# A change to a kernel

A Trainium2 kernel in Tile for eight cores. Each change is traced through the code before it is run; then its result is given, and at the end why.

## The inputs

From the reference program:

~~~python
kernel_name = 'mk_hybrid_d1_jaxref_r8_67dea5'
~~~

The reference program's inputs, by name, type and shape, before any split over the cores:

~~~text
L0_attn_a_x: bfloat16 [8, 512, 128]
L0_attn_a_Wi: bfloat16 [128, 512]
L0_attn_a_bi: bfloat16 [512]
L0_attn_a_Wx: bfloat16 [256, 384]
L0_attn_a_bx: bfloat16 [384]
L0_attn_a_Wdt: bfloat16 [64, 256]
L0_attn_a_bdt: bfloat16 [256]
L0_attn_a_A_log: bfloat16 [256, 64]
L0_attn_a_Dp: bfloat16 [256]
L0_attn_a_Wo: bfloat16 [256, 128]
L0_attn_a_bo: bfloat16 [128]
L0_attn_a_gamma: bfloat16 [128]
L0_attn_a_beta: bfloat16 [128]
L0_attn_b_Lambda_re: bfloat16 [64]
L0_attn_b_Lambda_im: bfloat16 [64]
L0_attn_b_B: bfloat16 [64, 128, 2]
L0_attn_b_C: bfloat16 [128, 64, 2]
L0_attn_b_D: bfloat16 [128]
L0_attn_b_log_step: bfloat16 [64, 1]
L0_ffn_Wg: bfloat16 [128, 8]
L0_ffn_W1: bfloat16 [8, 128, 256]
L0_ffn_W2: bfloat16 [8, 128, 256]
L0_ffn_W3: bfloat16 [8, 256, 128]
~~~

## The kernel

This version passes the check below.

~~~python
import math
import concourse.bass as bass
import concourse.tile as tile
from concourse import mybir
BF = mybir.dt.bfloat16
FP16 = mybir.dt.float16
F32 = mybir.dt.float32
I32 = mybir.dt.int32
ALU = mybir.AluOpType
ACT = mybir.ActivationFunctionType
L, D, DI, NS = 512, 128, 256, 64
NCH, CT = 4, 128
CHUNKS = ((0, 128), (128, 128), (256, 128), (384, 128))
SEG = 129
NAA = 4
UE = 16 * SEG
NE, HID = 8, 256
TWO_PI = 2.0 * math.pi
MAGIC = 12582912.0
def input_shard_spec():
    return {"L0_attn_a_x": (("core_a", "core_b", "hbm"), None, None)}
def kernel(tc, ins, outs):
    nc = tc.nc
    V, S, P, T, SY = nc.vector, nc.scalar, nc.gpsimd, nc.tensor, nc.sync
    g = {k[3:]: v for k, v in ins.items()}
    out = outs[0]
    from contextlib import ExitStack
    with ExitStack() as es, nc.allow_non_contiguous_dma(reason="small parameter loads"):
        cst = es.enter_context(tc.tile_pool(name="cst", bufs=1))
        big = es.enter_context(tc.tile_pool(name="big", bufs=2))
        dr = es.enter_context(tc.tile_pool(name="dr", bufs=1, space=bass.MemoryType.DRAM))
        psY = es.enter_context(tc.tile_pool(name="psY", bufs=2, space=bass.MemoryType.PSUM))
        psM = es.enter_context(tc.tile_pool(name="psM", bufs=6, space=bass.MemoryType.PSUM))
        def ct(shape, dt, name):
            return cst.tile(shape, dt, name=name)
        def mm_ps(shape=None, dt=F32):
            return psM.tile(shape or [128, 512], dt, name="psm")
        man = es.enter_context(tc.manual_schedule(engines={mybir.EngineType.Activation, mybir.EngineType.DVE,
                                                           mybir.EngineType.Pool, mybir.EngineType.PE, mybir.EngineType.SP}))
        x_sb = ct([128, NCH, D], BF, "x_sb")
        xr = g["attn_a_x"][0].rearrange("(c p) d -> p c d", p=128)
        wi = ct([128, 4 * 128], BF, "wi")
        wx = ct([128, 2, 384], BF, "wx")
        wdt = ct([64, DI], BF, "wdt")
        bi = ct([128, 4], BF, "bi")
        bx = ct([128, 3], BF, "bx")
        bxB = ct([64, 1], BF, "bxB")
        bdt = ct([128, 2], BF, "bdt")
        bdt2 = ct([128, 4], BF, "bdt2")
        dp = ct([128, 2], BF, "dp")
        alog = ct([128, 2, NS], BF, "alog")
        lp = ct([128, 3], BF, "lp")
        wo = ct([128, 2, D], BF, "wo")
        borow = ct([1, D], BF, "borow")
        gam = ct([128, D], BF, "gam")
        bet = ct([128, D], BF, "bet")
        dvec = ct([128, 1], BF, "dvec")
        w1 = ct([128, NE, HID], BF, "w1")
        w2 = ct([128, NE, HID], BF, "w2")
        w3 = ct([128, NE, 2, D], BF, "w3")
        wg = ct([128, NE], BF, "wg")
        bsb = ct([128, 2 * D], BF, "bsb")
        csb = ct([128, 2 * NS], BF, "csb")
        wof = ct([128, 2, D], F32, "wof")
        borf = ct([1, D], F32, "borf")
        onesf = ct([1, 128], F32, "onesf")
        def colvec(eng, t, src):
            eng.dma_start(out=t[:], in_=src[:].rearrange("(k p) -> p k", p=128))
        SY.dma_start(out=x_sb[:, 0:1, :], in_=xr[:, 0:1, :])
        S.dma_start(out=wi[:], in_=g["attn_a_Wi"][:, :])
        S.dma_start(out=wx[:], in_=g["attn_a_Wx"][:, :].rearrange("(k p) n -> p k n", p=128))
        colvec(SY, bi, g["attn_a_bi"])
        SY.dma_start(out=wdt[:], in_=g["attn_a_Wdt"][:, :])
        colvec(SY, bx, g["attn_a_bx"])
        colvec(SY, bdt, g["attn_a_bdt"])
        SY.dma_start(out=bxB[:], in_=g["attn_a_bx"][64:128].unsqueeze(1))
        for half in range(2):
            SY.dma_start(out=bdt2[64 * half:64 * half + 64, :], in_=g["attn_a_bdt"][:].rearrange("(b p) -> p b", p=64))
        SY.dma_start(out=x_sb[:, 1:4, :], in_=xr[:, 1:4, :])
        SY.dma_start(out=bet[:], in_=g["attn_a_beta"][:].unsqueeze(0).broadcast_to([128, D]))
        def tabs(name):
            S.preload_act_table_set(name)
        EXPT, SILU, SPLUS = "natural_log_exp_and_others", "silu_and_others", "softplus"
        ident = ct([128, 128], FP16, "ident")
        identf = ct([128, 128], F32, "identf")
        ones_f = ct([128, 128], BF, "ones_f")
        a_f = ct([128, 2, NS], F32, "a_f")
        DG0 = 32
        alog2 = ct([128, 4, NS], BF, "alog2")
        dgA = ct([128, 4, NS - DG0, 64], FP16, "dgA")
        dd = ct([128, 4, L], FP16, "dd")
        ident2 = ct([128, 64], FP16, "ident2")
        wdt2 = ct([64, 4, 2, 64], BF, "wdt2")
        V.memset(ones_f[:], 1.0)
        P.dma_start(out=alog[:], in_=g["attn_a_A_log"][:, :].rearrange("(h p) n -> p h n", p=128))
        P.affine_select(out=identf[:], in_=ones_f[:], pattern=[[-1, 128]], base=0, channel_multiplier=1,
                        compare_op=ALU.is_equal, fill=0.0)
        for half in range(2):
            P.dma_start(out=alog2[64 * half:64 * half + 64], in_=g["attn_a_A_log"][:, :].rearrange("(b p) n -> p b n", p=64))
        P.tensor_copy(out=ident[:], in_=identf[:])
        P.tensor_tensor(out=ident2[:], in0=ident[:, 0:64], in1=ident[:, 64:128], op=ALU.add)
        AAs = [ct([128, UE], F32, f"AA{i}") for i in range(NAA)]
        for a_ in AAs:
            P.memset(a_[:].rearrange("p (n t) -> p n t", t=SEG)[:, :, 0:1], 0.0)
        def sm(name, w=1):
            return ct([128, w], F32, "s5_" + name)
        lre, step, th, rho = sm("lre"), sm("step"), sm("th"), sm("rho")
        cs = sm("cs", 2)
        rrs = [sm("rr0"), sm("rr1")]
        xn = ct([128, NCH, D], F32, "xn")
        xb = ct([128, NCH, D], F32, "xb")
        delta = ct([128, 2, L], F32, "delta")
        u = ct([128, 2, L], F32, "u")
        g1 = ct([128, 2, L], F32, "g1")
        g2 = ct([128, 2, L], F32, "g2")
        bdram = dr.tile([NS, L], F32, name="bdram")
        outc = ct([128, NCH, D], BF, "outc")
        cy = ct([128, 2, NS], F32, "cy")
        xp = es.enter_context(tc.tile_pool(name="xp", bufs=3, reuse_waits="tile"))
        pro_es = ExitStack()
        pro = pro_es.enter_context(tc.tile_pool(name="pro", bufs=1))
        def pt(shape, dt, name):
            return pro.tile(shape, dt, name=name)
        mvs = pt([128, NCH, 2], F32, "mv")
        xnh = pt([128, L], FP16, "xnh")
        xnl = pt([128, L], FP16, "xnl")
        xs = pt([128, 2, L], F32, "xs")
        xsh = pt([128, 2, L], FP16, "xsh")
        xsl = pt([128, 2, L], FP16, "xsl")
        sres = pt([128, 2, L], F32, "sres")
        cf = pt([128, 2, L], F32, "cf")
        dB = pt([64, L], FP16, "dB")
        Bh = pt([64, CT], FP16, "Bh")
        Bl = pt([64, CT], FP16, "Bl")
        Bf = pt([64, L], F32, "Bf")
        eps = ct([128, 1], F32, "eps")
        V.memset(eps[:], 1e-5)
        def rstd(var, n):
            lv = xp.tile([128, n], F32, name=f"lv{n}")
            r = xp.tile([128, n], F32, name=f"rs{n}")
            S.activation(out=lv[:], in_=var, func=ACT.Ln, bias=eps[:])
            S.activation(out=r[:], in_=lv[:], func=ACT.Exp, scale=-0.5)
            return r
        def drain(*gs):
            for g_ in gs:
                for _ in g_:
                    pass
        def diag_build():
            a_2 = pt([128, 4, NS - DG0], F32, "a_2")
            a_hi = pt([128, 4, NS - DG0], FP16, "a_hi")
            a_s = pt([128, 4, NS - DG0], F32, "a_s")
            S.activation(out=a_2[:], in_=alog2[:, :, DG0:NS], func=ACT.Exp)
            yield
            P.tensor_scalar(out=a_2[:], in0=a_2[:], scalar1=-1.0, scalar2=-60000.0, op0=ALU.mult, op1=ALU.max)
            P.tensor_copy(out=a_hi[:], in_=a_2[:])
            P.tensor_copy(out=a_s[0:64], in_=a_hi[0:64])
            P.tensor_tensor(out=a_s[64:128], in0=a_2[64:128], in1=a_hi[64:128], op=ALU.subtract)
            yield
            W = 8
            for j in range(0, NS - DG0, W):
                for b in range(4):
                    P.tensor_tensor(out=dgA[:, b, j:j + W, :], in0=ident2[:].unsqueeze(1).broadcast_to([128, W, 64]),
                                    in1=a_s[:, b, j:j + W].unsqueeze(2).broadcast_to([128, W, 64]), op=ALU.mult)
                    if b % 2 == 1:
                        yield
        def p_inproj(blk, t0, n):
            ps = mm_ps([128, n])
            T.matmul(ps[:], wi[:, blk * 128:(blk + 1) * 128], xnh[:, t0:t0 + n], start=True, stop=False)
            T.matmul(ps[:], wi[:, blk * 128:(blk + 1) * 128], xnl[:, t0:t0 + n], start=False, stop=True)
            return ps
        def xdbl(lo, hi, t0, n):
            ps = mm_ps([128, n])
            i = 0
            for t_ in (xsh, xsl):
                for k in range(2):
                    T.matmul(ps[:hi - lo], wx[:, k, lo:hi], t_[:, k, t0:t0 + n], start=(i == 0), stop=(i == 3))
                    i += 1
            return ps
        def front(c0, n, extra_silu):
            t0, n_ = 128 * c0, 128 * n
            ts = slice(t0, t0 + n_)
            st = pt([128, n, 6], F32, f"st{c0}")
            for c in range(n):
                V.bn_stats(out=st[:, c, :], in_=x_sb[:, c0 + c, :])
            for c in range(n):
                V.bn_aggr(out=mvs[:, c0 + c, :], in_=st[:, c, :])
            r = rstd(mvs[:, c0:c0 + n, 1], n)
            if extra_silu:
                yield
                yield
            else:
                S.activation(out=a_f[:], in_=alog[:], func=ACT.Exp)
                tabs(SILU)
            psT = mm_ps([128, n_])
            for c in range(n):
                V.tensor_scalar(out=xn[:, c0 + c, :], in0=x_sb[:, c0 + c, :], scalar1=mvs[:, c0 + c, 0:1], scalar2=r[:, c:c + 1],
                                op0=ALU.subtract, op1=ALU.mult)
                T.transpose(psT[:, c * 128:(c + 1) * 128], xn[:, c0 + c, :], identf[:])
            yield
            if extra_silu:
                S.activation(out=xnh[:, ts], in_=psT[:], func=ACT.Copy)
                yield
            else:
                V.tensor_copy(out=xnh[:, ts], in_=psT[:])
            V.tensor_tensor(out=xnl[:, ts], in0=psT[:], in1=xnh[:, ts], op=ALU.subtract)
            pss = [p_inproj(blk, t0, n_) for blk in range(2)]
            if not extra_silu:
                V.tensor_copy(out=wdt2[:], in_=wdt[:].rearrange("p (b m) -> p b m", b=4).unsqueeze(2).broadcast_to([64, 4, 2, 64]))
            yield
            if extra_silu:
                tabs(SILU)
            for blk in range(2):
                S.activation(out=xs[:, blk, ts], in_=pss[blk][:], func=ACT.Silu, bias=bi[:, blk:blk + 1])
            if extra_silu:
                for blk in range(2):
                    ps = p_inproj(2 + blk, 0, L)
                    S.activation(out=sres[:, blk, :], in_=ps[:], func=ACT.Silu, bias=bi[:, 2 + blk:3 + blk])
                for j in range(2):
                    S.activation(out=cs[:, j:j + 1], in_=rrs[j][:], func=ACT.Sin)
                tabs(EXPT)
            else:
                tabs(SPLUS)
            yield
            for blk in range(2):
                V.tensor_copy(out=xsh[:, blk, ts], in_=xs[:, blk, ts])
            for blk in range(2):
                V.tensor_tensor(out=xsl[:, blk, ts], in0=xs[:, blk, ts], in1=xsh[:, blk, ts], op=ALU.subtract)
            psd = xdbl(0, 64, t0, n_)
            psb = xdbl(64, 128, t0, n_)
            yield
            V.tensor_scalar(out=dB[:, ts], in0=psd[0:64, :], scalar1=bx[0:64, 0:1], scalar2=None, op0=ALU.add)
            S.activation(out=Bf[:, ts], in_=psb[0:64, :], func=ACT.Identity, bias=bxB[:])
            if not extra_silu:
                V.tensor_copy(out=Bh[:], in_=Bf[:, ts])
                V.tensor_tensor(out=Bl[:], in0=Bf[:, ts], in1=Bh[:], op=ALU.subtract)
            SY.dma_start(out=bdram[:, ts], in_=Bf[:, ts])
            psx = []
            for h in range(2):
                ps = mm_ps([128, n_])
                T.matmul(ps[:], wdt[:, h * 128:(h + 1) * 128], dB[:, ts], start=True, stop=True)
                psx.append(ps)
            if extra_silu:
                tabs(SPLUS)
            for h in range(2):
                S.activation(out=delta[:, h, ts], in_=psx[h][:], func=ACT.Softplus, bias=bdt[:, h:h + 1])
            for b in range(4):
                ps = mm_ps([128, n_])
                T.matmul(ps[:], wdt2[:, b].rearrange("p r m -> p (r m)"), dB[:, ts], start=True, stop=True)
                S.activation(out=dd[:, b, ts], in_=ps[:], func=ACT.Softplus, bias=bdt2[:, b:b + 1])
            tabs(EXPT)
            yield
            if extra_silu:
                yield
            for h in range(2):
                V.tensor_tensor(out=u[:, h, ts], in0=delta[:, h, ts], in1=xs[:, h, ts], op=ALU.mult)
        def late_loads():
            colvec(SY, dp, g["attn_a_Dp"])
            for half in range(2):
                ps_ = slice(64 * half, 64 * half + 64)
                SY.dma_start(out=lp[ps_, 0:1], in_=g["attn_b_Lambda_re"][:].unsqueeze(1))
                SY.dma_start(out=lp[ps_, 1:2], in_=g["attn_b_Lambda_im"][:].unsqueeze(1))
                SY.dma_start(out=lp[ps_, 2:3], in_=g["attn_b_log_step"][:, :])
            SY.dma_start(out=gam[:], in_=g["attn_a_gamma"][:].unsqueeze(0).broadcast_to([128, D]))
            SY.dma_start(out=dvec[:], in_=g["attn_b_D"][:].unsqueeze(1))
            SY.dma_start(out=borow[:], in_=g["attn_a_bo"][:].unsqueeze(0))
            SY.dma_start(out=wo[:], in_=g["attn_a_Wo"][:, :].rearrange("(k p) n -> p k n", p=128))
            for half in range(2):
                ps_ = slice(64 * half, 64 * half + 64)
                SY.dma_start(out=bsb[ps_, :], in_=g["attn_b_B"][:, :, :].rearrange("p h r -> p (h r)"))
            SY.dma_start(out=csb[:], in_=g["attn_b_C"][:, :, :].rearrange("h p r -> h (p r)"))
            SY.dma_start(out=wg[:], in_=g["ffn_Wg"][:, :])
        def w_loads():
            SY.dma_start(out=w1[:], in_=g["ffn_W1"][:, :, :].rearrange("e c h -> c e h"))
            SY.dma_start(out=w2[:], in_=g["ffn_W2"][:, :, :].rearrange("e c h -> c e h"))
            SY.dma_start(out=w3[:], in_=g["ffn_W3"][:, :, :].rearrange("e (b p) c -> p e b c", p=128))
        def angles():
            P.tensor_scalar(out=lre[:], in0=lp[:, 0:1], scalar1=-1e-4, scalar2=None, op0=ALU.min)
            S.activation(out=step[:], in_=lp[:, 2:3], func=ACT.Exp)
            yield
            S.activation(out=rho[:], in_=lre[:], func=ACT.Exp, scale=step[:])
            P.tensor_tensor(out=th[:], in0=lp[:, 1:2], in1=step[:], op=ALU.mult)
            for j, off in ((0, 0.25), (1, 0.0)):
                kk, rr = sm(f"kk{j}"), rrs[j]
                P.tensor_scalar(out=kk[:], in0=th[:], scalar1=1.0 / TWO_PI, scalar2=off, op0=ALU.mult, op1=ALU.add)
                P.tensor_scalar(out=kk[:], in0=kk[:], scalar1=MAGIC, scalar2=None, op0=ALU.add)
                P.tensor_scalar(out=kk[:], in0=kk[:], scalar1=-MAGIC, scalar2=None, op0=ALU.add)
                P.tensor_scalar(out=rr[:], in0=th[:], scalar1=off * TWO_PI, scalar2=None, op0=ALU.add)
                P.tensor_scalar(out=kk[:], in0=kk[:], scalar1=-TWO_PI, scalar2=None, op0=ALU.mult)
                P.tensor_tensor(out=rr[:], in0=rr[:], in1=kk[:], op=ALU.add)
                P.tensor_scalar(out=rr[:], in0=rr[:], scalar1=3.1415925, scalar2=-3.1415925, op0=ALU.min, op1=ALU.max)
        def late_prologue():
            for h in range(2):
                ps = xdbl(128 + 128 * h, 256 + 128 * h, 0, L)
                yield
                S.activation(out=cf[:, h, :], in_=ps[:], func=ACT.Identity, bias=bx[:, 1 + h:2 + h])
            yield
            for h in range(2):
                P.tensor_tensor(out=g1[:, h, :], in0=cf[:, h, :], in1=sres[:, h, :], op=ALU.mult)
                yield
            for h in range(2):
                V.scalar_tensor_tensor(out=g2[:, h, :], in0=xs[:, h, :], scalar=dp[:, h:h + 1], in1=sres[:, h, :],
                                       op0=ALU.mult, op1=ALU.mult)
                yield
            P.tensor_tensor(out=xb[:], in0=x_sb[:], in1=bet[:].unsqueeze(1).broadcast_to([128, NCH, D]), op=ALU.add)
            P.tensor_copy(out=wof[:], in_=wo[:])
            P.tensor_copy(out=borf[:], in_=borow[:])
            P.memset(onesf[:], 1.0)
        ubs, hhs, bosd, ypd, X = {}, {}, {}, {}, {}
        units = []
        for ci, (t0, n_) in enumerate(CHUNKS):
            nq = UE // (n_ + 1)
            for q in range(NS // nq):
                for h in range(2):
                    units.append((ci, t0, n_, nq, q * nq, h))
        NU = len(units)
        first_of = {}
        for i, x_ in enumerate(units):
            first_of.setdefault(x_[0], i)
        def v3(t, n_):
            return t[:].rearrange("p (n t) -> p n t", t=SEG)
        def bos_load(qi):
            ci, t0, n_, nq, n0, h = units[qi]
            t = big.tile([128, nq, n_], F32, name="bos")
            SY.dma_start(out=t[:], in_=bdram[n0:n0 + nq, t0:t0 + n_].unsqueeze(0).broadcast_to([128, nq, n_]))
            bosd[ci, n0] = t
        def halfrange(s):
            qi, p = s // 2, s % 2
            nq = units[qi][3]
            return qi, p, range(p * nq // 2, (p + 1) * nq // 2)
        def exps(s):
            if s >= 2 * NU:
                return
            qi, p, jr = halfrange(s)
            ci, t0, n_, nq, n0, h = units[qi]
            AA = AAs[qi % NAA]
            if n0 >= (DG0 if ci == 0 else 48) and s != 15:
                for j in range(jr[0], jr[-1] + 1, 4):
                    pe = mm_ps([128, 4, CT])
                    for m in range(4):
                        for s2 in range(2):
                            T.matmul(pe[64 * s2:64 * s2 + 64, m, :], dgA[:, 2 * h + s2, n0 - DG0 + j + m, :], dd[:, 2 * h + s2, t0:t0 + n_],
                                     start=True, stop=True)
                    S.activation(out=v3(AA, n_)[:, j:j + 4, 1:SEG], in_=pe[:], func=ACT.Exp)
                return
            for j in jr:
                S.activation(out=v3(AA, n_)[:, j, 1:SEG], in_=delta[:, h, t0:t0 + n_], func=ACT.Exp, scale=a_f[:, h, n0 + j:n0 + j + 1])
        bps = []
        def bcast_first():
            for j in range(4):
                ps = mm_ps([128, 4, 128])
                for m in range(4):
                    n = 4 * j + m
                    T.matmul(ps[:, m, :], ident[0:64, n:n + 1].broadcast_to([64, 128]), Bh[:], start=True, stop=False)
                    T.matmul(ps[:, m, :], ident[0:64, n:n + 1].broadcast_to([64, 128]), Bl[:], start=False, stop=True)
                bps.append(ps)
        def ubm(s):
            if s >= 2 * NU:
                return
            qi, p, jr = halfrange(s)
            ci, t0, n_, nq, n0, h = units[qi]
            if p == 0:
                ubs[qi] = big.tile([128, UE], F32, name="ub")
            ub = ubs[qi]
            uu = u[:, h, t0:t0 + n_].unsqueeze(1)
            a, b = jr[0], jr[-1] + 1
            if qi < 2:
                for j in range(2 * p, 2 * p + 2):
                    V.tensor_tensor(out=v3(ub, n_)[:, 4 * j:4 * j + 4, 1:SEG], in0=bps[j][:], in1=uu.broadcast_to([128, 4, n_]), op=ALU.mult)
            else:
                (V if qi < 3 else P).tensor_tensor(out=v3(ub, n_)[:, a:b, 1:SEG], in0=bosd[ci, n0][:, a:b, :], in1=uu.broadcast_to([128, b - a, n_]), op=ALU.mult)
            if p == 0:
                if ci > 0:
                    P.tensor_copy(out=v3(ub, n_)[:, :, 0], in_=cy[:, h, n0:n0 + nq])
                else:
                    (V if qi < 4 else P).memset(v3(ub, n_)[:, :, 0:1], 0.0)
        def scan(s, part=0, parts=1):
            qi, p, jr = halfrange(s)
            ci, t0, n_, nq, n0, h = units[qi]
            if p == 0 and part == 0:
                hhs[qi] = big.tile([128, UE], F32, name="hh")
            hh = hhs[qi]
            w = UE // 2 // parts
            sl = slice(p * UE // 2 + part * w, p * UE // 2 + (part + 1) * w)
            V.tensor_tensor_scan(out=hh[:, sl], data0=AAs[qi % NAA][:, sl], data1=ubs[qi][:, sl], initial=0.0, op0=ALU.mult, op1=ALU.add)
        def ymm(s, part=0, parts=1):
            if s < 0:
                return
            qi, p, jr = halfrange(s)
            ci, t0, n_, nq, n0, h = units[qi]
            hh = hhs[qi]
            a, b = jr[0], jr[-1] + 1
            k_ = len(jr) // parts
            jr = jr[part * k_:(part + 1) * k_]
            first = first_of[ci] == qi and p == 0 and part == 0
            last = p == 1 and (qi + 1 == NU or units[qi + 1][0] != ci)
            if first:
                yp = psY.tile([128, 2, 128], F32, name="yp")
                for k in range(n_ // 128):
                    ypd[t0 // 128 + k] = (yp, 128 * k)
            ypt = ypd[t0 // 128][0]
            if ci < NCH - 1 and p == 1 and part == parts - 1:
                P.tensor_copy(out=cy[:, h, n0:n0 + nq], in_=v3(hh, n_)[:, :, n_])
            for n in jr:
                T.matmul(ypt[:, h, 0:n_], identf[:], v3(hh, n_)[:, n, 1:SEG], start=(first and n == 0), stop=(last and n == nq - 1))
        def s5_consts(G):
            COS = ct([128, L], F32, "COS")
            SIN = ct([128, L], F32, "SIN")
            dgD = ct([128, 128], F32, "dgD")
            rho_t = ct([128, CT], F32, "rho_t")
            bbT = ct([128, 2, 128], F32, "bbT")
            ccT = ct([128, 2, 128], F32, "ccT")
            X["s5"] = (COS, SIN, bbT, ccT, dgD, rho_t)
            G.memset(COS[:, 0:1], 1.0)
            G.memset(SIN[:, 0:1], 0.0)
            cc = ct([128, 10, 2], F32, "s5_cc")
            G.tensor_copy(out=cc[:, 0, :], in_=cs[:])
            tq = ct([128, 2, 256], F32, "s5t")
            t3 = ct([128, 2], F32, "s5s")
            n_ = 1
            for k in range(9):
                ck, sk = cc[:, k, 0:1], cc[:, k, 1:2]
                S.activation(out=tq[:, 0, :n_], in_=SIN[:, :n_], func=ACT.Copy, scale=sk)
                S.activation(out=tq[:, 1, :n_], in_=COS[:, :n_], func=ACT.Copy, scale=sk)
                V.tensor_tensor(out=t3[:], in0=cc[:, k, :], in1=sk.broadcast_to([128, 2]), op=ALU.mult)
                yield
                V.scalar_tensor_tensor(out=COS[:, n_:2 * n_], in0=COS[:, :n_], scalar=ck, in1=tq[:, 0, :n_], op0=ALU.mult, op1=ALU.subtract)
                V.scalar_tensor_tensor(out=SIN[:, n_:2 * n_], in0=SIN[:, :n_], scalar=ck, in1=tq[:, 1, :n_], op0=ALU.mult, op1=ALU.add)
                V.scalar_tensor_tensor(out=cc[:, k + 1, 0:1], in0=ck, scalar=ck, in1=t3[:, 1:2], op0=ALU.mult, op1=ALU.subtract)
                V.tensor_tensor(out=cc[:, k + 1, 1:2], in0=t3[:, 0:1], in1=t3[:, 0:1], op=ALU.add)
                n_ *= 2
                yield
            fre, fim, nr, ni, den, t_ = sm("fre"), sm("fim"), sm("nr"), sm("ni"), sm("den"), sm("t_")
            lim = sm("lim")
            G.tensor_copy(out=lim[:], in_=lp[:, 1:2])
            G.tensor_tensor(out=nr[:], in0=cs[:, 0:1], in1=rho[:], op=ALU.mult)
            G.tensor_scalar(out=nr[:], in0=nr[:], scalar1=-1.0, scalar2=None, op0=ALU.add)
            G.tensor_tensor(out=ni[:], in0=cs[:, 1:2], in1=rho[:], op=ALU.mult)
            G.tensor_tensor(out=den[:], in0=lre[:], in1=lre[:], op=ALU.mult)
            G.tensor_tensor(out=t_[:], in0=lim[:], in1=lim[:], op=ALU.mult)
            G.tensor_tensor(out=den[:], in0=den[:], in1=t_[:], op=ALU.add)
            yield
            V.reciprocal(out=den[:], in_=den[:])
            yield
            t2 = sm("t2")
            G.tensor_tensor(out=t_[:], in0=ni[:], in1=lim[:], op=ALU.mult)
            G.tensor_tensor(out=t2[:], in0=nr[:], in1=lre[:], op=ALU.mult)
            G.tensor_tensor(out=fre[:], in0=t2[:], in1=t_[:], op=ALU.add)
            G.tensor_tensor(out=fre[:], in0=fre[:], in1=den[:], op=ALU.mult)
            G.tensor_tensor(out=t_[:], in0=nr[:], in1=lim[:], op=ALU.mult)
            G.tensor_tensor(out=t2[:], in0=ni[:], in1=lre[:], op=ALU.mult)
            G.tensor_tensor(out=fim[:], in0=t2[:], in1=t_[:], op=ALU.subtract)
            G.tensor_tensor(out=fim[:], in0=fim[:], in1=den[:], op=ALU.mult)
            co = ct([128, 4], F32, "s5_co")
            for ps_, cols in ((slice(0, 64), (fre, (fim, -1.0), fim, fre)), (slice(64, 128), (fim, fre, (fre, -1.0), fim))):
                for j, it in enumerate(cols):
                    if isinstance(it, tuple):
                        G.tensor_scalar(out=co[ps_, j:j + 1], in0=it[0][ps_, :], scalar1=it[1], scalar2=None, op0=ALU.mult)
                    else:
                        G.tensor_copy(out=co[ps_, j:j + 1], in_=it[ps_, :])
            yield
            b3 = bsb[:].rearrange("p (h r) -> p h r", r=2)
            psbb = mm_ps([128, 2, 128])
            bbs = []
            for j in range(2):
                t1 = ct([128, D], F32, f"s5b{j}")
                bb = ct([128, D], F32, f"s5bb{j}")
                V.tensor_scalar(out=t1[:], in0=b3[:, :, 0], scalar1=co[:, 2 * j:2 * j + 1], scalar2=None, op0=ALU.mult)
                V.scalar_tensor_tensor(out=bb[:], in0=b3[:, :, 1], scalar=co[:, 2 * j + 1:2 * j + 2], in1=t1[:], op0=ALU.mult, op1=ALU.add)
                T.transpose(psbb[:, j, :], bb[:], identf[:])
            yield
            yield
            V.tensor_copy(out=bbT[:], in_=psbb[:])
            c3 = csb[:].rearrange("h (p r) -> h p r", r=2)
            c2 = ct([128, 2, 2, NS], F32, "c2")
            G.tensor_copy(out=c2[:, 0, 0, :], in_=c3[:, :, 0])
            G.tensor_scalar(out=c2[:, 0, 1, :], in0=c3[:, :, 1], scalar1=-1.0, scalar2=None, op0=ALU.mult)
            G.tensor_copy(out=c2[:, 1, 0, :], in_=c2[:, 0, 1, :])
            G.tensor_scalar(out=c2[:, 1, 1, :], in0=c3[:, :, 0], scalar1=-1.0, scalar2=None, op0=ALU.mult)
            pscc = mm_ps([128, 2, 128])
            for j in range(2):
                T.transpose(pscc[:, j, :], c2[:, j].rearrange("p a n -> p (a n)"), identf[:])
            V.tensor_scalar(out=dgD[:], in0=identf[:], scalar1=dvec[:], scalar2=None, op0=ALU.mult)
            P.tensor_copy(out=rho_t[:], in_=rho[:].broadcast_to([128, CT]))
            yield
            yield
            V.tensor_copy(out=ccT[:], in_=pscc[:])
        def chain(cs_, E, late=False):
            nc_ = len(cs_)
            R = range(nc_)
            def wt(shape, dt, name):
                return [wk.tile(shape, dt, name=f"{name}{i}") for i in R]
            def xt(shape, dt, name):
                return [xp.tile(shape, dt, name=f"{name}{i}") for i in R]
            def stats(ts_):
                mv = xp.tile([128, nc_, 2], F32, name=f"mv_{nc_}")
                st = wk.tile([128, nc_, 6], F32, name=f"st_{nc_}")
                for i in R:
                    V.bn_stats(out=st[:, i, :], in_=ts_[i][:])
                for i in R:
                    V.bn_aggr(out=mv[:, i, :], in_=st[:, i, :])
                return mv
            def norm(ts_, mv, r, name):
                o = wt([128, D], F32, name)
                for i in R:
                    V.tensor_scalar(out=o[i][:], in0=ts_[i][:], scalar1=mv[:, i, 0:1], scalar2=r[:, i:i + 1], op0=ALU.subtract, op1=ALU.mult)
                return o
            def tsl(i):
                return slice(cs_[i] * CT, (cs_[i] + 1) * CT)
            y1 = wt([128, 2, CT], F32, "y1")
            for i in R:
                yp, off = ypd[cs_[i]]
                V.tensor_tensor(out=y1[i][:], in0=yp[:, :, off:off + 128], in1=g1[:, :, tsl(i)], op=ALU.mult)
            yield
            for i in R:
                E.tensor_tensor(out=y1[i][:], in0=y1[i][:], in1=g2[:, :, tsl(i)], op=ALU.add)
            pz = [mm_ps([128, D]) for i in R]
            for i in R:
                T.matmul(pz[i][:], onesf[:], borf[:], start=True, stop=False)
                for h in range(2):
                    T.matmul(pz[i][:], y1[i][:, h, :], wof[:, h, :], start=False, stop=(h == 1))
            yield
            yield
            z = xt([128, D], F32, "z")
            for i in R:
                V.tensor_tensor(out=z[i][:], in0=pz[i][:], in1=xn[:, cs_[i], :], op=ALU.add)
            mv = stats(z)
            yield
            r = rstd(mv[:, :, 1], nc_)
            if E is P:
                yield
            zn = norm(z, mv, r, "zn")
            yield
            x1 = xt([128, D], F32, "x1")
            for i in R:
                E.tensor_tensor(out=zn[i][:], in0=zn[i][:], in1=gam[:], op=ALU.mult)
                E.tensor_tensor(out=x1[i][:], in0=zn[i][:], in1=xb[:, cs_[i], :], op=ALU.add)
            yield
            X[cs_[0], 1] = x1
            mv = stats(x1)
            yield
            def ffn(xin, mv, k):
                r = rstd(mv[:, :, 1], nc_)
                tail = E is V
                if tail:
                    tabs(SILU)
                if E is P:
                    yield
                xf = norm(xin, mv, r, "xf")
                pst = [mm_ps([128, 128]) for i in R]
                for i in R:
                    T.transpose(pst[i][:], xf[i][:], identf[:])
                yield
                xh, xl = xt([128, 128], FP16, "xh"), xt([128, 128], FP16, "xl")
                for i in R:
                    V.tensor_copy(out=xh[i][:], in_=pst[i][:])
                    V.tensor_tensor(out=xl[i][:], in0=pst[i][:], in1=xh[i][:], op=ALU.subtract)
                psl = mm_ps([128, 2, NE])
                for i in R:
                    T.matmul(psl[:, i, :], xh[i][:], wg[:], start=(i == 0), stop=False)
                    T.matmul(psl[:, i, :], xl[i][:], wg[:], start=False, stop=(i == nc_ - 1))
                yield
                m8, lgm = xt([128, 8], F32, "m8"), xt([128, NE], F32, "lgm")
                th_, em, hd, wv = wt([128, NE], F32, "th"), xt([128, NE], F32, "em"), xt([128, 1], F32, "hd"), xt([128, NE], F32, "wv")
                V.max(out=m8[0][:], in_=psl[:, 0, :])
                V.tensor_scalar(out=lgm[0][:], in0=psl[:, 0, :], scalar1=m8[0][:, 0:1], scalar2=None, op0=ALU.subtract)
                V.tensor_scalar(out=hd[0][:], in0=m8[0][:, 0:1], scalar1=m8[0][:, 1:2], scalar2=0.5, op0=ALU.subtract, op1=ALU.mult)
                V.tensor_scalar(out=em[0][:], in0=psl[:, 0, :], scalar1=m8[0][:, 1:2], scalar2=0.5, op0=ALU.is_ge, op1=ALU.mult)
                def gate():
                    S.activation(out=th_[0][:], in_=lgm[0][:], func=ACT.Tanh, bias=hd[0][:])
                def weights():
                    V.scalar_tensor_tensor(out=wv[0][:], in0=th_[0][:], scalar=1.0, in1=em[0][:], op0=ALU.add, op1=ALU.mult)
                def mmj(w_, j):
                    pg = mm_ps()
                    for m in range(4):
                        e, b = 2 * j + m // 2, m % 2
                        T.matmul(pg[:, m * 128:(m + 1) * 128], w_[:, e, b * 128:(b + 1) * 128], xh[0][:], start=True, stop=(k == 3))
                        if k == 1:
                            T.matmul(pg[:, m * 128:(m + 1) * 128], w_[:, e, b * 128:(b + 1) * 128], xl[0][:], start=False, stop=True)
                    return pg
                if not tail:
                    hs_ = [mmj(w1, j) for j in range(4)]
                hid = wt([128, NE, 2, 128], FP16, "hid")
                se = wt([128, NE, D], FP16, "se")
                pso = {}
                i = 0
                def silu(j, psh):
                    if late and k == 3:
                        if j == 0:
                            X["shl"] = big.tile([128, 16, CT], F32, name="bos")
                        t = X["shl"][:, 4 * j:4 * j + 4, :].rearrange("p a t -> p (a t)")
                    else:
                        t = w1p.tile([128, 512], F32, name=f"sh{j}")[:]
                    S.activation(out=t, in_=psh[:], func=ACT.Silu)
                    return t
                def fin(j, t, psg):
                    V.tensor_tensor(out=hid[0][:, 2 * j:2 * j + 2].rearrange("p e b t -> p (e b t)"), in0=psg[:], in1=t, op=ALU.mult)
                def w3pair(j):
                    pe_ = mm_ps([128, 2, D])
                    for m in range(2):
                        for b in range(2):
                            T.matmul(pe_[:, m, :], hid[0][:, 2 * j + m, b, :], w3[:, 2 * j + m, b, :], start=(b == 0), stop=(b == 1))
                    return pe_
                def wspair(j, pe_):
                    t = se[0][:, 2 * j:2 * j + 2, :]
                    if j % 2 == 1:
                        V.tensor_tensor(out=t, in0=pe_[:], in1=wv[0][:, 2 * j:2 * j + 2].unsqueeze(2).broadcast_to([128, 2, D]), op=ALU.mult)
                    else:
                        for m in range(2):
                            S.activation(out=t[:, m, :], in_=pe_[:, m, :], func=ACT.Copy, scale=wv[0][:, 2 * j + m:2 * j + m + 1])
                def accpair(j):
                    if j == 0:
                        pso[0] = mm_ps([128, D])
                    for m in range(2):
                        T.matmul(pso[0][:], ident[:], se[0][:, 2 * j + m, :], start=(j == 0 and m == 0), stop=(j == 3 and m == 1))
                def w3mm(j):
                    pe_ = mm_ps([128, 4, D])
                    for m in range(4):
                        for b in range(2):
                            T.matmul(pe_[:, m, :], hid[0][:, 4 * j + m, b, :], w3[:, 4 * j + m, b, :], start=(b == 0), stop=(b == 1))
                    return pe_
                def wscale(j, pe_):
                    for m in range(4):
                        e = 4 * j + m
                        S.activation(out=se[0][:, e, :], in_=pe_[:, m, :], func=ACT.Copy, scale=wv[0][:, e:e + 1])
                def accmm(j):
                    if j == 0:
                        pso[0] = mm_ps([128, D])
                    for m in range(4):
                        e = 4 * j + m
                        T.matmul(pso[0][:], ident[:], se[0][:, e, :], start=(e == 0), stop=(e == NE - 1))
                if tail:
                    h0, g0 = mmj(w1, 0), mmj(w2, 0)
                    t0_ = silu(0, h0)
                    h1, g1_ = mmj(w1, 1), mmj(w2, 1)
                    t1_ = silu(1, h1)
                    gate()
                    fin(0, t0_, g0)
                    h2, g2_ = mmj(w1, 2), mmj(w2, 2)
                    t2_ = silu(2, h2)
                    fin(1, t1_, g1_)
                    weights()
                    h3, g3_ = mmj(w1, 3), mmj(w2, 3)
                    t3_ = silu(3, h3)
                    p0 = w3pair(0)
                    wspair(0, p0)
                    p1 = w3pair(1)
                    fin(2, t2_, g2_)
                    fin(3, t3_, g3_)
                    wspair(1, p1)
                    p2 = w3pair(2)
                    wspair(2, p2)
                    p3 = w3pair(3)
                    wspair(3, p3)
                    for j in range(4):
                        accpair(j)
                    if k == 1:
                        tabs(EXPT)
                else:
                    yield
                    inside = late and k == 3
                    if not inside:
                        tabs(SILU)
                    gate()
                    ts_ = [silu(j, hs_[j]) for j in range(4)]
                    if not inside:
                        tabs(EXPT)
                    if late and k == 3:
                        yield
                        gs = [mmj(w2, j) for j in range(2)]
                        yield
                        weights()
                        fin(0, ts_[0], gs[0])
                        gs.append(mmj(w2, 2))
                        yield
                        fin(1, ts_[1], gs[1])
                        gs.append(mmj(w2, 3))
                        pa = w3mm(0)
                        yield
                        fin(2, ts_[2], gs[2])
                        yield
                        fin(3, ts_[3], gs[3])
                        pb = w3mm(1)
                        yield
                        wscale(0, pa)
                        yield
                        V.tensor_tensor(out=se[0][:, 4:8, :], in0=pb[:], in1=wv[0][:, 4:8].unsqueeze(2).broadcast_to([128, 4, D]), op=ALU.mult)
                        yield
                        accmm(0)
                        accmm(1)
                        yield
                        V.tensor_tensor(out=outc[:, cs_[0], :], in0=pso[0][:], in1=xin[0][:], op=ALU.add)
                        return
                    gs = [mmj(w2, j) for j in range(2)]
                    yield
                    yield
                    weights()
                    for j in range(2):
                        fin(j, ts_[j], gs[j])
                    gs += [mmj(w2, j) for j in range(2, 4)]
                    pa = w3mm(0)
                    yield
                    for j in range(2, 4):
                        fin(j, ts_[j], gs[j])
                    wscale(0, pa)
                    pb = w3mm(1)
                    accmm(0)
                    yield
                    wscale(1, pb)
                    accmm(1)
                yield
                for i in R:
                    c = cs_[i]
                    if k == 1:
                        X[c, 2] = xp.tile([128, D], F32, name=f"x2{i}")
                        V.tensor_tensor(out=X[c, 2][:], in0=pso[i][:], in1=xin[i][:], op=ALU.add)
                    else:
                        V.tensor_tensor(out=outc[:, c, :], in0=pso[i][:], in1=xin[i][:], op=ALU.add)
            yield from ffn(x1, mv, 1)
            x2 = [X[c, 2] for c in cs_]
            mv = stats(x2)
            yield
            COS, SIN, bbT, ccT, dgD, rho_t = X["s5"]
            r = rstd(mv[:, :, 1], nc_)
            if E is P:
                yield
            un = norm(x2, mv, r, "un")
            pst = [mm_ps([128, 128]) for i in R]
            for i in R:
                T.transpose(pst[i][:], un[i][:], identf[:])
            yield
            unT = wt([128, 128], F32, "unT")
            for i in R:
                if E is P:
                    S.activation(out=unT[i][:], in_=pst[i][:], func=ACT.Copy)
                else:
                    V.tensor_copy(out=unT[i][:], in_=pst[i][:])
            psv = [mm_ps([128, 2, CT]) for i in R]
            for i in R:
                for j in range(2):
                    T.matmul(psv[i][:, j, :], bbT[:, j, :], unT[i][:], start=True, stop=True)
            yield
            v1, v2 = wt([128, CT], F32, "v1"), wt([128, CT], F32, "v2")
            for i in R:
                V.tensor_tensor(out=v1[i][:], in0=psv[i][:, 0, :], in1=COS[:, tsl(i)], op=ALU.mult)
                V.tensor_tensor(out=v2[i][:], in0=psv[i][:, 1, :], in1=SIN[:, tsl(i)], op=ALU.mult)
            yield
            for i in R:
                E.tensor_tensor(out=v1[i][:], in0=v1[i][:], in1=v2[i][:], op=ALU.add)
            yield
            zc = wt([128, 2, CT], F32, "zc")
            for i in R:
                zz = xp.tile([128, CT], F32, name="zz")
                V.tensor_tensor_scan(out=zz[:], data0=rho_t[:], data1=v1[i][:],
                                     initial=(0.0 if cs_[i] == 0 else X["zz"][:, CT - 1:CT]), op0=ALU.mult, op1=ALU.add)
                X["zz"] = zz
                P.tensor_tensor(out=zc[i][:, 0, :], in0=zz[:], in1=COS[:, tsl(i)], op=ALU.mult)
                E.tensor_tensor(out=zc[i][:, 1, :], in0=zz[:], in1=SIN[:, tsl(i)], op=ALU.mult)
            psy = [mm_ps([128, D]) for i in R]
            for i in R:
                T.matmul(psy[i][:], unT[i][:], dgD[:], start=True, stop=False)
                for j in range(2):
                    T.matmul(psy[i][:], zc[i][:, j, :], ccT[:, j, :], start=False, stop=(j == 1))
            yield
            yield
            x3 = xt([128, D], F32, "x3")
            for i in R:
                V.tensor_tensor(out=x3[i][:], in0=psy[i][:], in1=x2[i][:], op=ALU.add)
            mv = stats(x3)
            yield
            yield from ffn(x3, mv, 3)
        gens = []
        def advance(newest=False):
            for g_ in list(gens[-1:] if newest else gens):
                try:
                    next(g_)
                except StopIteration:
                    gens.remove(g_)
        tabs(EXPT)
        drain(front(0, 1, False))
        drain(diag_build())
        V.tensor_scalar(out=a_f[:], in0=a_f[:], scalar1=-1.0, scalar2=-60000.0, op0=ALU.mult, op1=ALU.max)
        bcast_first()
        bos_load(2)
        ubm(0)
        exps(0)
        late_loads()
        ubm(1)
        exps(1)
        bos_load(4)
        w_loads()
        def second():
            yield from front(1, 3, True)
            yield from late_prologue()
        starts = {1: [second], 4: [angles], 10: [lambda: s5_consts(P)], 17: [lambda: chain([0], P)], 33: [lambda: chain([1], P)], 49: [lambda: chain([2], P, True)]}
        for s_ in range(2 * NU):
            if s_ == 15:
                pro_es.close()
                w1p = es.enter_context(tc.tile_pool(name="w1p", bufs=1, reuse_waits="tile"))
                wk = es.enter_context(tc.tile_pool(name="wk", bufs=2, reuse_waits="tile"))
            for mk in starts.get(s_, []):
                gens.append(mk())
            advance()
            if s_ == 0:
                for k_ in range(2, 4):
                    exps(k_)
            exps(s_ + 4)
            if s_ + 2 >= 6:
                ubm(s_ + 2)
            if s_ < 48:
                scan(s_)
                if s_ < 4:
                    ubm(s_ + 2)
            else:
                scan(s_, 0, 2)
                ymm(s_ - 1, 1, 2)
                if 48 < s_ < 63:
                    advance(True)
                scan(s_, 1, 2)
                ymm(s_, 0, 2)
            if s_ < 48:
                ymm(s_ - 1)
                if s_ == 47:
                    ymm(47, 0, 2)
            if s_ % 4 == 2 and s_ >= 6 and s_ // 2 + 3 < NU:
                bos_load(s_ // 2 + 3)
        ymm(2 * NU - 1, 1, 2)
        ca, cb = gens
        c3 = chain([3], V)
        def run(order):
            for ch in order.split():
                if ch[0] == "W":
                    ps = mm_ps()
                    for _ in range(int(ch[1:])):
                        T.matmul(ps[:], wi[:, 0:128], wi[:], start=True, stop=True)
                    continue
                g_ = {"A": ca, "B": cb, "C": c3}[ch[0]]
                for _ in range(int(ch[1:] or 1)):
                    next(g_, None)
        run("A2 C2 A C2 B C3 A C B A W1 C W1")
        every = ct([128, 8, 2, D], BF, "every")
        every2 = ct([128, 8, D], BF, "every2")
        every3 = ct([128, 8, D], BF, "every3")
        with tc.collective(replica_groups=[list(range(8))], shared_outs=[every[:], every2[:], every3[:]], sems=3) as ccx:
            r0, r1, r2 = ccx.sems
            ccx.remote_dma_broadcast_einops(every[:].rearrange("p r c d -> p r (c d)"), outc[:, 0:2, :].rearrange("p c d -> p (c d)"),
                                            remote_sem=r0, repeat="R p f -> S p R f")
            run("C C B W2 C B C B2 C C C2 B B W4 C B C B C B")
            ccx.remote_dma_broadcast_einops(every2[:], outc[:, 2, :], remote_sem=r1, repeat="R p f -> S p R f")
            drain(c3)
            ccx.remote_dma_broadcast_einops(every3[:], outc[:, 3, :], remote_sem=r2, repeat="R p f -> S p R f")
            ccx.wait_inc(r0, 16, acquire=[every[:]])
            ccx.wait_inc(r1, 16, acquire=[every2[:]])
            ccx.wait_inc(r2, 16, acquire=[every3[:]])
        for r in range(8):
            SY.dma_start(out=out[r].rearrange("(c p) d -> p c d", p=128)[:, 0:2, :], in_=every[:, r])
        for r in range(2):
            SY.dma_start(out=out[4 * r:4 * r + 4, 256:384, :].rearrange("r p d -> p r d"), in_=every2[:, 4 * r:4 * r + 4, :])
        for r in range(2):
            S.dma_start(out=out[4 * r:4 * r + 4, 384:512, :].rearrange("r p d -> p r d"), in_=every3[:, 4 * r:4 * r + 4, :])
~~~

## The check

Each version is built for the chip and then run in the instruction-level simulator with its race detector on. The run must end, and the outputs must be finite and agree with the reference within bounds. A version can fail by a data race, a semaphore race, a deadlock, NaN or inf, wrong values, a read of memory that it has not written, or a refusal by the build. The simulator fills memory that was never written with NaN and refuses most reads of bytes that still belong to an earlier tile. Tile gives a tile its slot at its first write; tiles of one tag take their slots in the order in which the code first writes them, while other ready work may be reordered; a deadlock over slots is found when the kernel is built.

## Change 1, to the kernel above

~~~diff
--- before.py
+++ after.py
@@ -791,7 +791,7 @@
         def second():
             yield from front(1, 3, True)
             yield from late_prologue()
-        starts = {1: [second], 4: [angles], 10: [lambda: s5_consts(P)], 17: [lambda: chain([0], P)], 33: [lambda: chain([1], P)], 49: [lambda: chain([2], P, True)]}
+        starts = {1: [second], 4: [angles], 10: [lambda: s5_consts(P)], 18: [lambda: chain([0], P)], 33: [lambda: chain([1], P)], 49: [lambda: chain([2], P, True)]}
         for s_ in range(2 * NU):
             if s_ == 15:
                 pro_es.close()
~~~

### Trace

1. The diff has one hunk. In `starts`, the key of `lambda: chain([0], P)` moves from 17 to 18, so every `next` of chain 0 happens one trip of `s_` later. Touched by timing only: `yp` (psY, 2 slots), tag `psm` (6 banks), `wk` (2), `xp` (3), `w1p` tags `sh0..3` (1 slot each), `X["zz"]`, and the list `gens`.

2. Does `ca, cb = gens` still unpack two? Counting yields with E = P and k = 1, 3 gives 36 calls: ffn(1) starts in call 8 and ends in 18, psv is in 21, the scan in 24, ffn(3) runs in 26..36. Chain 0 call c now runs at s = 17+c, so call 36 is at 53 (previously 52). Chain 1 starts at 33 and has made 31 calls by s = 63. Chain 2 has at most 29. `second`, `angles` and `s5_consts` (26 calls, s = 10..35) are gone. Two generators remain, in the same order.

3. Does the later read of `yp` hold up chunk 2? A chunk has 16 half-steps. `ymm(15)` is emitted at s = 16, `ymm(16)` writes the second slot at 17, and `ymm(32)` needs the first slot at 33. The y1 read of chunk 0 is on VectorE at s = 18, well before 33. That place closes.

4. Constants and carries: `bbT` is written at s = 33 and `ccT` at 35; chain 0 uses them at 38 and 41. `X["zz"]` is set by chain 0 at 41, by chain 1 at 56, and by chain 2 at 60, because `advance(True)` doubles its pace. The order 0, 1, 2 holds.

5. What of `w1p`, with one slot per tag? Chain 1 ffn(1) writes sh0..3 in call 13 (s = 45); it reads sh0,1 in `fin` at call 15 (s = 47), and sh2,3 at call 16 (s = 48). Chain 0 ffn(3) call 31 is now at s = 48, and chain 0 precedes chain 1 in `gens`. Thus ScalarE meets silu(2) before chain 1's fin(2) is emitted. Can this be a cycle? fin(2) runs on VectorE and needs old sh2, plus gs[2] from TensorE; neither needs ScalarE beyond its blocked point provided gs[2] has a bank.

6. Banks at that place: at s = 47 chain 0 call 30 puts four hs tiles beside chain 1's gs0, gs1, six in all. Chain 1 call 15 then runs fin(0), fin(1), freeing two banks for gs[2], gs[3]. `w3mm(0)` needs another. At s = 48 chain 0's silu(0) needs only sh0, already released by fin(0); it frees an hs bank, so pa proceeds. VectorE reaches fin(2) after `scan(47)`, whose AA came from `exps(47)` at s = 43, and whose hh slot is already held. So fin(2), fin(3) release sh2, sh3, and silu(2), silu(3) follow. `weights()` needs th from chain 1's gate at 45. No cycle; chain 0's gs0, gs1 then take freed banks, with pa, pb and pso making five.

7. Other bank trips. s = 45: pst of chain 0, and hs of chain 1 until its silus, 5; then gs0, gs1. s = 32: psbb, gs2, gs3, pa, 4. s = 33: pscc, pa, pb, pso, 4. s = 49: gs0, gs1, pb, pso and chain 2's pz, 5. s = 50: pso, pz, gs2, gs3, pa, 5. s = 40..43: `exps` opens two banks, released by its own Exp, beside psy, pst or psl. None exceeds six.

8. `wk` and `xp`: hid and se of chain 1 live at 47..49, chain 0's ffn(3) at 50..52, and chain 2's from 56: at most two. `mv_1` is held from stats to norm, two calls on; chain 0's holds (18–20, 26–28) meet at most one of chain 1's. x2 has one tile per chain, three slots. These close.

9. Values: each tile's writer and reader remain the same program text, and Tile adds the semaphores. The Trainium skill's page on PSUM warns of bank collisions between engines; here no live tiles share a bank, and the accumulation groups keep their order. `outc[:, 0]` is written at 53, before the first broadcast.

10. Weighing: the riskiest new place is chain 0's silu over sh2, sh3 at s = 48; fin(2) and fin(3) on VectorE close it, needing nothing behind the blocked ScalarE entry. No fault was found; the forecast is a pass.

Verdict before the run: it passes the check (chance of passing: 88 in 100).

### Result

The version passed the check.

## Why change 1 passed

A near version read memory that it had not written, or went out of bounds:

~~~text
concourse.bass_interp.WorkerFailure: Worker process crashed during simulation: 2 (exit code 1), 3 (exit code 1), 5 (exit code 1), 8 (exit code 1)
Worker 2 raised RuntimeError: Attempt to read data for sbuf tensor outc_186 (id: 58) accessed memory that's partially uninitialized
(The other workers' errors are in this exception's `raised`, and on stderr.)
~~~

From that version to this one:

~~~diff
--- before.py
+++ after.py
@@ -792,5 +792,5 @@
             yield from front(1, 3, True)
             yield from late_prologue()
-        starts = {1: [second], 4: [angles], 10: [lambda: s5_consts(P)], 17: [lambda: chain([0], P)], 34: [lambda: chain([1], P)], 49: [lambda: chain([2], P, True)]}
+        starts = {1: [second], 4: [angles], 10: [lambda: s5_consts(P)], 18: [lambda: chain([0], P)], 33: [lambda: chain([1], P)], 49: [lambda: chain([2], P, True)]}
         for s_ in range(2 * NU):
             if s_ == 15:
~~~

For chains 1 and 2, emission ends by fixed counts, not by completion. A P-engine chain that is not late writes `outc[:, c, :]` in its 36th `next`.

Chain 0 gets all its calls from `advance()` in the loop. Moved from key 17 to 18, it ends at `s_` = 53 instead of 52. That leaves ten trips, 54 to 63, so the move costs chain 0 no call, and `ca, cb = gens` still finds chains 1 and 2.

Chain 1 has no such room. Started at 33 it gets 31 calls by `s_` = 63. `run("A2 C2 A C2 B C3 A C B A W1 C W1")` adds five, which makes exactly 36. No later `run` string has an `A`, and only `c3` is drained.

The near version starts chain 1 at 34: 30 + 5 = 35 calls. Its generator stops after `wscale(1, pb)` and `accmm(1)`, so the final add into `outc[:, 1, :]` is never emitted. The first broadcast reads `outc[:, 0:2, :]`. That is the message's read of `outc_186`, "partially uninitialized": slice 0 is written, slice 1 is not. The entry `33: [lambda: chain([1], P)]`, with the five `A` calls, prevents it. The deciding rule, that a read needs an emitted writer, is the checker's, and the counts come from the code.

On a chip. No chip run of this version is shown, and a pass in the simulator leaves that open.

The trace in hindsight. Step 2 decided it: 36 calls, chain 0 done at 53, two generators left. It stopped at chain 1's 31 calls and did not add the five `A` calls that bring it to 36; step 9 covers only `outc[:, 0]`. The tightest count was therefore left unproved, though the change does not alter it.

Step 2 is false in two places. "ffn(1) starts in call 8": call 8 takes the x1 stats and yields, so ffn(1) starts in call 9. "ffn(3) runs in 26..36": call 26 adds x3 and takes stats, so it runs in 27..36.

The pass settles for this build and simulator the doubts of steps 5 to 8 over `w1p`, banks and slots.

To carry over. When a generator's start trip moves, count its `next` calls in the loop and in the `run` strings against the call that writes its output, because for a chain that `run` advances by fixed counts and nothing drains, a call short drops the write without any error at emission.
